# A change to a kernel

A Trainium2 kernel in raw Bass. Each change is traced through the code before it is run; then its result is given, and at the end why.

## The inputs

The reference program's inputs, by name, type and shape:

~~~text
x: float32 [16, 256, 128]
ctx_1024: float32 [16, 1601, 128]
L0_attn_Wq: float32 [128, 128]
L0_attn_bq: float32 [128]
L0_attn_Wk: float32 [128, 128]
L0_attn_bk: float32 [128]
L0_attn_Wv: float32 [128, 128]
L0_attn_bv: float32 [128]
L0_attn_Wo: float32 [128, 128]
L0_attn_bo: float32 [128]
L0_xattn_prefix_k: float32 [10, 128]
L0_xattn_prefix_v: float32 [10, 128]
L0_ffn_wg: float32 [64, 128]
L0_ffn_shared_w1: float32 [768, 128]
L0_ffn_shared_w2: float32 [128, 384]
L0_ffn_expert_w1: float32 [64, 768, 128]
L0_ffn_expert_w2: float32 [64, 128, 384]
~~~

## The kernel

This version passes the check below. Parts that the changes do not touch are left out, as marked.

~~~python
from contextlib import ExitStack
import numpy as np
import concourse.bass as bass
from concourse import mybir
F32 = mybir.dt.float32
BF16 = mybir.dt.bfloat16
I32 = mybir.dt.int32
ALU = mybir.AluOpType
ACT = mybir.ActivationFunctionType
AX = mybir.AxisListType
P = 128
BATCHES, SEQ, DIM = 16, 256, 128
TOKENS = BATCHES * SEQ
TILES = TOKENS // P
CTX, PREFIX = 1601, 10
KEYS = CTX + PREFIX
KCH = -(-KEYS // P)
KLAST = KEYS - (KCH - 1) * P
CLAST = CTX - (KCH - 1) * P
EXPERTS, TOPK, CAP, FFN = 64, 8, 160, 384
FCH = FFN // P
SLOTS = EXPERTS * CAP
HALF = CAP // 2
SPARE = CAP
ZROWS = 76
ROW = DIM + EXPERTS + 1
EPS = 1e-5
STEP = 4
RING = 8
BANK = 512
CHOSEN = 16384
FLOAT_EPS = float(np.finfo(np.float32).eps)
FAR = 1.0e6
EW = 2 * FFN + FCH * DIM
C_ID, C_MASK, C_TRI, C_BASE = 0, P, 2 * P, 3 * P
C_COS = C_BASE + EXPERTS
C_SIN = C_COS + 2 * SEQ
C_END = C_SIN + 2 * SEQ
def constants():
# ... lines 40 to 44 left out
    for w, scale in enumerate((np.float32(DIM) ** -0.5, 1.0)):
# ... lines 46 to 50 left out
    return c
def wait(eng, sem, value):
    if isinstance(value, int) and value <= 0:
        return
    eng.wait_ge(sem, value)
def wait_apart(eng, met, sem, value):
    if isinstance(value, int):
        return wait(eng, sem, value)
    value = eng.to_reg(value)
    eng.wait_ge(met, 1)
    eng.wait_ge(sem, value)
class Chain:
    def __init__(self, eng, sem, item, per):
        self.eng, self.sem, self.base, self.per, self.n = eng, sem, item * per, per, 0
    def __call__(self, instruction, met=None):
        instruction.then_inc(self.sem, 1)
        self.n += 1
        self.need(self.n, met)
    def mark(self, instruction):
        instruction.then_inc(self.sem, 1)
        self.n += 1
        return self.n
    def need(self, n, met=None):
        if met is not None:
            wait_apart(self.eng, met, self.sem, self.base + n)
        else:
            self.eng.wait_ge(self.sem, self.base + n)
    def end(self):
        assert self.n == self.per, (self.n, self.per)
def decoder_layer(nc, x, ctxT, ctxN, preT, preV, wqkvo, bcol, bo, wgT, sw, ew, cst, out):
    slots = nc.dram_tensor("slots", [SLOTS, ROW], F32, kind="Internal").ap()
    acc1 = nc.dram_tensor("acc1", [TOKENS + SPARE, DIM], F32, kind="Internal").ap()
    es = ExitStack()
    with es:
        def sb(name, shape, dt=F32):
            return es.enter_context(nc.sbuf_tensor(name, shape, dt))
        def sem(name):
            return es.enter_context(nc.semaphore(name))
        X = sb("X", [P, TILES, DIM])
        x3T = sb("x3T", [P, TOKENS])
        C = sb("C", [P, C_END])
        ident = C[:, C_ID:C_ID + P]
        W = sb("W", [P, 6, DIM])
        bias = sb("bias", [P, 5])
        bo_all = sb("bo_all", [P, DIM])
        WG = sb("WG", [P, EXPERTS])
        SW = sb("SW", [P, EW])
        mhalf = sb("mhalf", [P, 2 * STEP])
        tri = sb("tri", [P, P], BF16)
        ones = sb("ones", [P, P], BF16)
        chosen = sb("chosen", [P, P], BF16)
        maskb = sb("maskb", [P, P], BF16)
        identb = sb("identb", [P, P], BF16)
        st1 = sb("st1", [P, 4, 6])
        mv1 = sb("mv1", [P, 4, 2])
        rs1 = sb("rs1", [P, 4])
        vv1 = sb("vv1", [P, 4])
        bv_all = sb("bv_all", [P, P])
        xn = sb("xn", [P, 4, DIM])
        xnT = sb("xnT", [P, 2, SEQ])
        rc = sb("rc", [P, 2, 2 * SEQ])
        rsn = sb("rsn", [P, 2, 2 * SEQ])
        qk = sb("qk", [P, 2, 2 * SEQ])
        v1 = sb("v1", [P, STEP, SEQ])
        pr = sb("pr", [P, 2, 3 * P])
        nm1 = sb("nm1", [P, 2, 2])
        sm1 = sb("sm1", [P, STEP, 2])
# ... lines 118 to 120 left out
        KT = sb("KT", [P, 2, KEYS])
        V = sb("V", [P, 2, KCH, DIM])
# ... lines 123 to 152 left out
        before = sb("before", [P, 2, EXPERTS], BF16)
# ... lines 154 to 161 left out
        o3 = pe2f[:, FCH * BANK:FCH * BANK + 2 * BANK].rearrange("p (a n c) -> p a n c", a=2, n=4)
        g3 = pTf[:, 0:2 * FCH * BANK].rearrange("p (a j c) -> p a j c", a=2, j=FCH)
        EWT = sb("EWT", [P, STEP, EW])
# ... lines 165 to 167 left out
        xeT = sb("xeT", [P, 2, CAP])
        sil4 = sb("sil4", [P, 2, FCH * CAP])
        g4 = sb("g4", [P, 2, FCH * CAP])
        yT = sb("yT", [P, 2, CAP])
        yr = sb("yr", [HALF, STEP, 2, DIM])
        ps = es.enter_context(nc.psum_tensor("ps", [P, 8, BANK], F32))
        s_x0 = sem("s_x0")
        s_x1 = sem("s_x1")
        s_attn = sem("s_attn")
        s_ffn = sem("s_ffn")
        s_bvw = sem("s_bvw")
        s_kvfix = sem("s_kvfix")
        s_blank = sem("s_blank")
        s_tok0 = sem("s_tok0")
        s_fill = sem("s_fill")
        s_ready = sem("s_ready")
        s_poolc = sem("s_poolc")
        a_x = sem("a_x")
        a_stats = sem("a_stats")
        a_rstd = sem("a_rstd")
        a_xn = sem("a_xn")
        a_xnTp = sem("a_xnTp")
        a_xnT = sem("a_xnT")
        a_qkp = sem("a_qkp")
        a_vp = sem("a_vp")
        a_rope = sem("a_rope")
        a_qk = sem("a_qk")
        a_v = sem("a_v")
        a_sc = sem("a_sc")
# ... lines 197 to 202 left out
        a_oT = sem("a_oT")
        a_outp = sem("a_outp")
        a_x1 = sem("a_x1")
# ... lines 206 to 227 left out
        b_x3T = sem("b_x3T")
        b_lg = sem("b_lg")
        b_lmax = sem("b_lmax")
        b_lexp = sem("b_lexp")
        b_mask = sem("b_mask")
        b_rank = sem("b_rank")
        b_rkd = sem("b_rkd")
# ... lines 235 to 239 left out
        d_gate = sem("d_gate")
        d_up = sem("d_up")
        d_sil = sem("d_sil")
        d_g = sem("d_g")
        d_y = sem("d_y")
        d_o = sem("d_o")
        d_st = [sem("d_st0"), sem("d_st1")]
# ... lines 247 to 257 left out
        e_y = sem("e_y")
        e_add = [sem("e_add0"), sem("e_add1")]
        f_add = sem("f_add")
        def tile_of(t):
            return X[:, bass.ds(t, 1), :].rearrange("p a c -> p (a c)")
        block = es.enter_context(nc.Block())
        @block.sync
        def _(sp):
            xt = x.rearrange("(n p) c -> p n c", p=P)
            first = 2 * STEP
            sp.dma_start(X[:, 0:first, :], xt[:, 0:first, :]).then_inc(s_x0, 16)
            sp.dma_start(C[:, :], cst).then_inc(s_attn, 16)
            sp.dma_start(W[:, :, :], wqkvo).then_inc(s_attn, 16)
            sp.dma_start(bias[:, :], bcol).then_inc(s_attn, 16)
            sp.dma_start(bo_all[:, :], bo.to_broadcast([P, DIM])).then_inc(s_attn, 16)
            sp.dma_start(X[:, first:TILES, :], xt[:, first:TILES, :]).then_inc(s_x1, 16)
            sp.dma_start(WG[:, :], wgT).then_inc(s_ffn, 16)
            sp.dma_start(SW[:, :], sw).then_inc(s_ffn, 16)
            for p in range(2):
                sp.dma_start(KT[:, p, CTX:KEYS], preT).then_inc(s_kvfix, 16)
                sp.dma_start(V[CLAST:KLAST, p, KCH - 1, :], preV).then_inc(s_kvfix, 16)
            def load_ctx(b, p, after):
                if after:
                    sp.wait_ge(b_sc, 4 * (b - 1))
                sp.dma_start(KT[:, p, 0:CTX], ctxT[b]).then_inc(k_in[p], 16)
                if after:
                    sp.wait_ge(b_pv, 2 * (b - 1))
                whole = (KCH - 1) * P
                src = ctxN[b]
                sp.dma_start(V[:, p, 0:KCH - 1, :], src[0:whole, :].rearrange("(n p) c -> p n c", p=P))\
                    .then_inc(v_in[p], 16)
                sp.dma_start(V[0:CLAST, p, KCH - 1, :], src[whole:CTX, :]).then_inc(v_in[p], 16)
# ... lines 290 to 292 left out
            for h in range(2):
                sp.dma_start(slots.rearrange("(n h p) c -> h p n c", h=2, p=HALF)[h],
                             blank[:, h, :].unsqueeze(1).to_broadcast([HALF, EXPERTS, ROW])).then_inc(s_fill, 16)
            rest = (TOKENS + SPARE) // ZROWS
            sp.dma_start(acc1.rearrange("(n p) c -> p n c", p=ZROWS),
# ... lines 298 to 300 left out
            with sp.Fori(1, BATCHES // 2) as k:
                for p in range(2):
                    load_ctx(2 * k + p, p, True)
            def load_expert(e, i, after):
                if after:
                    sp.wait_ge(e_yTp, e - STEP + 1)
                sp.dma_start(EWT[:, i, :], ew[e]).then_inc(w_in[i], 16)
            def load_rows(e, i):
                sp.dma_start(er[:, i, :, :], slots[bass.ds(e * CAP, CAP), :].rearrange("(h p) c -> p h c", h=2))\
                    .then_inc(r_in[i], 16)
            for i in range(STEP):
                load_expert(i, i, False)
            ov = out[0:TOKENS, :].rearrange("(n p) c -> p n c", p=P)
            with sp.Fori(0, TOKENS // BANK // 2) as k:
                for p in range(2):
                    sp.wait_ge(d_o, 2 * k + p + 1)
                    sp.dma_start(ov[:, bass.ds(8 * k + 4 * p, 4), :], o3[:, p, :, :]).then_inc(d_st[p], 16)
            for i in range(RING):
                sp.wait_ge(b_scat[i], 16 * (TOPK * TILES // RING + 1))
            for i in range(STEP):
                load_rows(i, i)
            with sp.Fori(1, EXPERTS // STEP) as k:
                for i in range(STEP):
                    load_expert(k * STEP + i, i, True)
                    sp.wait_ge(e_xTp, (k - 1) * STEP + i + 1)
                    sp.wait_ge(e_row, (k - 1) * STEP + i + 1)
                    load_rows(k * STEP + i, i)
        @block.gpsimd
        def _(pool):
            last_slot, last_row = pool.to_reg(SLOTS - 1), pool.to_reg(TOKENS + SPARE - 1)
            pool.memset(ones[:, :], 1.0)
            pool.memset(mhalf[:, :], -0.5).then_inc(a_norm2, 1)
            pool.memset(before[:, :, :], 0.0).then_inc(s_poolc, 1)
            pool.memset(blank[:, :, :], 0.0).then_inc(s_poolc, 1)
            pool.wait_ge(s_poolc, 2)
            pool.iota(blank[:, :, ROW - 1:ROW].bitcast(I32), pattern=[[HALF, 2], [0, 1]], base=TOKENS,
                      channel_multiplier=1).then_inc(s_blank, 1)
            pool.iota(tok0[:, :], pattern=[[P, RING]], base=-P * RING, channel_multiplier=1).then_inc(s_tok0, 1)
            pool.wait_ge(s_tok0, 1)
            for i in range(RING):
                pool.dma_start(rows[:, i, ROW - 1:ROW].bitcast(I32), tok0[:, i:i + 1]).then_inc(b_scat[i], 16)
            def period(b, r, k, lo, hi):
                if lo <= -2:
                    n = 2 * (r % 2)
                    pool.wait_ge(a_stats, b + 3)
                    pool.tensor_tensor(rs1[:, n:n + 2], vv1[:, n:n + 2], mhalf[:, 0:2], ALU.pow).then_inc(a_rstd, 1)
                if lo <= -1 <= hi:
                    if isinstance(b, int) and b == -1:
                        pool.wait_ge(s_bvw, 3)
                    pool.wait_ge(a_xn, b + 2)
                    xb = X[:, bass.ds(2 * (b + 1), 2), :]
                    pool.tensor_tensor(xb, xb, bo_all[:, :].unsqueeze(1).to_broadcast([P, 2, DIM]), ALU.add)\
                        .then_inc(a_x, 1)
                if lo <= 0 <= hi:
                    pool.wait_ge(a_rope, 2 * b + 2)
                    wait(pool, a_sc, b - 1)
                    pool.tensor_tensor(qk[:, r % 2, :], rc[:, r % 2, :], rsn[:, r % 2, :], ALU.add).then_inc(a_qk, 1)
                if r == STEP - 1 and lo <= 4 <= hi:
                    wait_apart(pool, s_blank, a_stats2, b - 3)
                    pool.tensor_scalar(ms2[:, :], mv2[:, :, 0], -1.0, None, ALU.mult).then_inc(a_neg2, 1)
                    rs = rs2[:, bass.ds(2 * (b - 7), 2 * STEP)]
                    pool.tensor_tensor(rs, vv2[:, :], mhalf[:, :], ALU.pow).then_inc(a_rstd2, 1)
                    pool.wait_ge(a_neg2, k)
                    pool.wait_ge(a_rstd2, k)
                    pool.tensor_tensor(nm2[:, bass.ds(2 * (b - 7), 2 * STEP)], ms2[:, :], rs, ALU.mult)\
                        .then_inc(a_norm2, 1)
            periods(pool, period, BATCHES, 2, 4)
            def scatter(t, r, ks):
                wait_apart(pool, s_blank, b_idx, t + 1)
                for k in ks:
                    pool.indirect_dma_start(slots, bass.IndirectOffsetOnAxis(ap=idx[:, r, k:k + 1], axis=0),
                                            rows[:, r, :], None, bounds_check=last_slot, oob_is_err=False)\
                        .then_inc(b_scat[r], 16)
            def period(t, r, floor, lo, hi):
                if lo <= 4 <= hi:
                    scatter(t - 4, (r - 4) % RING, range(TOPK))
            pool.wait_ge(s_fill, 64)
            tiles(pool, period)
            def add(e, i, k):
                if not (isinstance(e, int) and e < 2):
                    pool.wait_ge(e_add[i % 2], 32 * (2 * k + i // 2))
                wait_apart(pool, s_blank, e_y, e + 1)
                for h in range(2):
                    acc = out if i % 2 == 0 else acc1
                    pool.indirect_dma_start(
                        acc, bass.IndirectOffsetOnAxis(ap=tok4[:, i, h:h + 1].bitcast(I32), axis=0),
                        yr[:, i, h, :], None, bounds_check=last_row, oob_is_err=True,
                        compute_op=ALU.add).then_inc(e_add[i % 2], 16)
            for p in range(2):
                pool.wait_ge(d_st[p], 16 * (TOKENS // BANK // 2))
            for i in range(STEP):
                add(i, i, 0)
# ... lines 393 to 395 left out
            for p in range(2):
                pool.wait_ge(e_add[p], 32 * (EXPERTS // 2))
            pool.dma_start(out[0:TOKENS, :].rearrange("(p r) c -> p (r c)", p=P),
                           acc1[0:TOKENS, :].rearrange("(p r) c -> p (r c)", p=P),
# ... lines 400 to 402 left out
        def _(pe):
            pe.wait_ge(s_attn, 4 * 16)
            mm, tr = pe.matmul, pe.transpose
            pe.wait_ge(s_bvw, 1)
            mm(ps[:, 6, 0:DIM], bv_all[:, :], W[:, 5, :], start=True, stop=True).then_inc(s_bvw, 1)
            pe.wait_ge(s_ready, 1)
            def period(b, r, k, lo, hi):
                p, o = r % 2, 1 - r % 2
                if isinstance(b, int) and b == 0:
                    pe.wait_ge(s_bvw, 3)
                if lo <= 0 <= hi:
                    pe.wait_ge(a_xnT, b + 1)
                    wait(pe, a_rope, 2 * b)
                    for w in range(2):
                        for i in range(2):
                            last = mm(ps[:, w, i * SEQ:(i + 1) * SEQ], W[:, 2 * w + i, :], xnT[:, p, :],
                                      start=True, stop=True)
                        last.then_inc(a_qkp, 1)
                    wait(pe, a_v, b)
                    for i in range(2):
                        last = mm(ps[:, 2, i * P:(i + 1) * P], xnT[:, p, i * P:(i + 1) * P], W[:, 4, :],
                                  start=True, stop=True)
                    last.then_inc(a_vp, 1)
                if lo <= -1 <= hi:
                    pe.wait_ge(a_xn, b + 2)
                    wait(pe, a_xnT, b + 1)
                    for i in range(2):
                        last = tr(ps[:, 7, i * P:(i + 1) * P], xn[:, 2 * o + i, :], ident)
                    last.then_inc(a_xnTp, 1)
                if lo <= 1 <= hi:
                    pe.wait_ge(a_qk, b)
                    wait(pe, a_exp, b - 1)
                    for q0, c0, width in ((0, 0, P), (P, P, SEQ)):
                        mm(ps[:, 3, c0:c0 + width], qk[:, o, q0:q0 + P], qk[:, o, SEQ:SEQ + width],
                           start=True, stop=False)
                        last = mm(ps[:, 3, c0 + q0:c0 + q0 + P], identb[:, :], maskb[:, :], start=False, stop=True)
                    last.then_inc(a_sc, 1)
                if lo <= 2 <= hi:
                    pe.wait_ge(a_exp, b - 1)
                    wait(pe, a_prT, b - 2)
                    for i in range(3):
                        last = tr(ps[:, 4, i * P:(i + 1) * P], pr[:, p, i * P:(i + 1) * P], ident)
                    last.then_inc(a_prTp, 1)
                if lo <= 3 <= hi:
                    pe.wait_ge(a_prT, b - 2)
                    pe.wait_ge(a_v, b - 2)
                    wait(pe, a_oT, b - 3)
                    v = v1[:, (r + 1) % STEP, :]
                    mm(ps[:, 5, 0:SEQ], v[:, 0:P], prT[:, o, 0:SEQ], start=True, stop=False)
                    mm(ps[:, 5, P:SEQ], v[:, P:SEQ], prT[:, o, SEQ:3 * P], start=False, stop=True).then_inc(a_oTp, 1)
                if lo <= 4 <= hi:
                    pe.wait_ge(a_oT, b - 3)
                    if isinstance(b, int):
                        wait(pe, a_x1, b - 4)
                    for i in range(2):
                        last = mm(ps[:, 6, i * P:(i + 1) * P], oT[:, p, i * P:(i + 1) * P], W[:, 5, :],
                                  start=True, stop=True)
                    last.then_inc(a_outp, 1)
            periods(pe, period, BATCHES, 2, 4)
            def period(t, r, floor, lo, hi):
                if isinstance(t, int) and t == 1:
                    pe.wait_ge(a_x1, BATCHES)
                p, o = r % 2, 1 - r % 2
                batch = (r // 2) % 2
                before_batch = ((r - 1) // 2) % 2
                def scores(half):
                    for i in range(2 * half, 2 * half + 2):
                        c0, c1 = i * BANK, min(KEYS, (i + 1) * BANK)
                        last = mm(ps[:, i, 0:c1 - c0], q2T[:, p, :], KT[:, batch, c0:c1], start=True, stop=True)
                    last.then_inc(b_sc, 1)
                def transposed(gr):
                    wait(pe, b_exp, t)
                    if gr == 1:
                        wait(pe, b_pTd, t - 1)
                    if gr == 2:
                        wait(pe, b_pTa, t)
                    if gr == 3:
                        wait(pe, b_pTb, t)
                    for n in range(4 * gr, min(KCH, 4 * gr + 4)):
                        w = P if n < KCH - 1 else KLAST
                        last = tr(ps[0:w, 4 + gr % 2, (n % 4) * P:(n % 4 + 1) * P], pe2[:, o, n * P:n * P + w], ident)
                    last.then_inc(b_pTp, 1)
                def values(n0, n1):
                    for n in range(n0, n1):
                        w = P if n < KCH - 1 else KLAST
                        last = mm(ps[:, 6, 0:DIM], pT[0:w, o, n * P:(n + 1) * P], V[0:w, before_batch, n, :],
                                  start=(n == 0), stop=(n == KCH - 1))
                    return last
                if lo <= 4 <= hi:
                    wait(pe, b_mask, t - 3)
                    wait(pe, b_lexp, t - 3)
                    mm(ps[:, 7, 0:EXPERTS], tri[:, :], mask[:, p, :], start=True, stop=False)
                    mm(ps[:, 7, 0:EXPERTS], chosen[:, :], mask[:, p, :], start=False, stop=False)
                    mm(ps[:, 7, 0:EXPERTS], ones[:, :], before[:, p, :], start=False, stop=True).then_inc(b_rank, 1)
                if lo <= 0 <= hi:
                    wait(pe, b_q2T, t + 1)
# ... lines 499 to 502 left out
                if lo <= 3 <= hi:
                    wait(pe, b_x3n, t - 2)
                    wait(pe, b_rkd, t - 3)
                    tr(ps[:, 7, 0:P], rows[:, (r - 3) % RING, 0:DIM], ident).then_inc(b_x3Tp, 1)
                if lo <= 1 <= hi:
                    transposed(0)
                    transposed(1)
                if lo <= 3 <= hi:
                    wait(pe, b_x3T, t - 2)
                    mm(ps[:, 7, 0:EXPERTS], x3s[:, o, :], WG[:, :], start=True, stop=True).then_inc(b_lg, 1)
                if lo <= 0 <= hi:
                    scores(1)
# ... lines 515 to 531 left out
                    values(8, KCH).then_inc(b_pv, 1)
            for used in (a_v, a_exp, a_prT):
                pe.wait_ge(used, BATCHES)
            pe.wait_ge(a_rope, 2 * BATCHES)
            pe.wait_ge(s_kvfix, 64)
            pe.wait_ge(s_ffn, 2 * 16)
            pe.wait_ge(s_poolc, 2)
            pe.wait_ge(s_ready, 2)
            tiles(pe, period)
            def up3(c, p):
                for j in range(FCH):
                    if not (isinstance(c, int) and c == 0):
                        pe.wait_ge(d_g, 3 * c - FCH + j + 1)
                    for bank, f, s in ((3 + j, FFN + j * P, d_gate), (j, j * P, d_up)):
                        mm(ps[:, bank, :], SW[:, f:f + P], x3T[:, bass.ds(c * BANK, BANK)],
                           start=True, stop=True).then_inc(s, 1)
            def down3(c, p):
                pe.wait_ge(d_g, 3 * c + 3)
                if not (isinstance(c, int) and c < 2):
                    pe.wait_ge(d_o, c - 1)
                for i in range(4):
                    for j in range(FCH):
                        last = mm(ps[:, 6 + p, i * P:(i + 1) * P], g3[:, p, j, i * P:(i + 1) * P],
                                  SW[:, 2 * FFN + j * DIM:2 * FFN + (j + 1) * DIM],
                                  start=(j == 0), stop=(j == FCH - 1))
                last.then_inc(d_y, 1)
            pe.wait_ge(b_x3T, TILES)
            pe.wait_ge(b_lexp, TILES)
            pe.wait_ge(b_rkd, TILES)
            up3(0, 0)
            up3(1, 1)
            down3(0, 0)
            def two3(k):
                for p in range(2):
                    up3(2 * k + p, p)
                    down3(2 * k + p - 1, 1 - p)
            two3(1)
            with pe.Fori(2, TOKENS // BANK // 2) as k:
                two3(k)
            down3(TOKENS // BANK - 1, 1)
            def step(e, i, k, lo, hi):
                p = i % 2
                if lo <= 0 <= hi:
                    pe.wait_ge(e_xT, e + 1)
                    pe.wait_ge(w_in[i], 16 * (k + 1))
                    if not (isinstance(e, int) and e < 2):
                        pe.wait_ge(e_g, e - 1)
                    for f0, bank in ((FFN, 3), (0, 1)):
                        for j in range(FCH):
                            last = mm(ps[:, bank + p, j * CAP:(j + 1) * CAP], EWT[:, i, f0 + j * P:f0 + (j + 1) * P],
                                      xeT[:, p, :], start=True, stop=True)
                        last.then_inc(e_h, 1)
                if lo <= -1 <= hi:
                    i1 = (i + 1) % STEP
                    pe.wait_ge(r_in[i1], 16 * (k + 1 + (i + 1) // STEP))
                    if not (isinstance(e, int) and e < 0):
                        pe.wait_ge(e_xT, e + 1)
                    for h in range(2):
                        last = tr(ps[:, 0, h * HALF:(h + 1) * HALF], er[:, i1, h, 0:DIM], ident[0:HALF, 0:HALF])
                    last.then_inc(e_xTp, 1)
                if lo <= 1 <= hi:
                    pe.wait_ge(e_g, e)
                    if not (isinstance(e, int) and e < 2):
                        pe.wait_ge(e_yT, e - 1)
                    w = EWT[:, (i - 1) % STEP, 2 * FFN:]
                    for j in range(FCH):
                        last = mm(ps[:, 5, 0:CAP], w[:, j * DIM:(j + 1) * DIM], g4[:, 1 - p, j * CAP:(j + 1) * CAP],
                                  start=(j == 0), stop=(j == FCH - 1))
                    last.then_inc(e_yTp, 1)
                if lo <= 2 <= hi:
                    pe.wait_ge(e_yT, e - 1)
                    if not (isinstance(e, int) and e < 3):
                        pe.wait_ge(e_y, e - 2)
                    for h in range(2):
                        last = tr(ps[0:HALF, 6, h * P:(h + 1) * P], yT[:, p, h * HALF:(h + 1) * HALF], ident)
                    last.then_inc(e_yp, 1)
            pe.wait_ge(d_o, TOKENS // BANK)
            periods(pe, step, EXPERTS, 1, 2)
        @block.scalar
        def _(act):
            def period(b, r, k, lo, hi):
                p, o = r % 2, 1 - r % 2
                if lo <= 0 <= hi:
                    act.wait_ge(a_vp, b + 1)
                    act.activation(v1[:, r, :], ps[:, 2, 0:SEQ], ACT.Copy).then_inc(a_v, 1)
                if lo <= -1 <= hi:
                    act.wait_ge(a_xnTp, b + 2)
                    act.activation(xnT[:, o, :], ps[:, 7, 0:SEQ], ACT.Copy).then_inc(a_xnT, 1)
                if lo <= 2 <= hi:
                    act.wait_ge(a_prTp, b - 1)
                    act.activation(prT[:, p, :], ps[:, 4, 0:3 * P], ACT.Copy).then_inc(a_prT, 1)
                if lo <= 1 <= hi:
                    act.wait_ge(a_max, b)
                    for i, (c0, c1) in enumerate(((0, P), (P, 3 * P))):
                        last = act.activation(pr[:, o, c0:c1], ps[:, 3, c0:c1], ACT.Exp, bias=nm1[:, o, i:i + 1],
                                              accum_out=sm1[:, (r - 1) % STEP, i:i + 1])
                    last.then_inc(a_exp, 1)
                if lo <= 3 <= hi:
                    act.wait_ge(a_oTp, b - 2)
                    act.activation(oT[:, o, :], ps[:, 5, 0:SEQ], ACT.Copy).then_inc(a_oT, 1)
            periods(act, period, BATCHES, 2, 4)
            def period(t, r, floor, lo, hi):
                p, o = r % 2, 1 - r % 2
                if isinstance(t, int) and t in (-1, 3):
                    act.wait_ge(a_norm2, 2 if t < 0 else BATCHES // STEP + 1)
                if lo <= -1 <= hi:
                    wait(act, b_q2Tp, t)
                    act.activation(q2n[:, o, :], tile_of(t + 1), ACT.Identity, bias=nm2[:, bass.ds(t + 1, 1)],
                                   scale=rs2[:, bass.ds(t + 1, 1)]).then_inc(b_q2n, 1)
                if lo <= 3 <= hi:
                    wait(act, b_x3Tp, t - 2)
                    act.activation(x3s[:, o, :], ps[:, 7, 0:P], ACT.Copy)
                    act.activation(x3T[:, bass.ds((t - 3) * P, P)], ps[:, 7, 0:P], ACT.Copy).then_inc(b_x3T, 1)
                def taken(gr, s):
                    wait(act, b_pTp, 4 * (t - 1) + gr + 1)
                    wait(act, b_pv, t - 2)
                    act.activation(pT[:, o, gr * BANK:(gr + 1) * BANK], ps[:, 4 + gr % 2, :], ACT.Copy).then_inc(s, 1)
                if lo <= 1 <= hi:
                    taken(0, b_pTa)
                    taken(1, b_pTb)
                if lo <= 3 <= hi:
                    wait(act, b_lmax, t - 2)
                    act.activation(gt[:, o, :], ps[:, 7, 0:EXPERTS], ACT.Exp, bias=nlm[:, o:o + 1],
                                   accum_out=gsum[:, o:o + 1]).then_inc(b_lexp, 1)
                if lo <= 1 <= hi:
                    taken(2, b_pTc)
                if lo <= 0 <= hi:
                    wait(act, b_max, t + 1)
                    wait(act, b_pTp, 4 * (t - 1))
                    act.activation(pe2[:, p, :], ps[:, 0:4, :].rearrange("p a b -> p (a b)")[:, 0:KEYS], ACT.Exp,
                                   bias=nmx[:, p:p + 1], accum_out=sm2[:, r % 4:r % 4 + 1]).then_inc(b_exp, 1)
                if lo <= -1 <= hi:
                    wait(act, b_q2Tp, t + 2)
                    act.activation(q2T[:, o, :], ps[:, 4, 0:P], ACT.Copy).then_inc(b_q2T, 1)
            tiles(act, period)
            def silu3(c):
                for j in range(FCH):
                    act.wait_ge(d_gate, 3 * c + j + 1)
                    if not (isinstance(c, int) and c == 0):
                        act.wait_ge(d_g, 3 * c - FCH + j + 1)
                    act.activation(sil3[:, j, :], ps[:, 3 + j, :], ACT.Silu).then_inc(d_sil, 1)
            silu3(0)
            with act.Fori(1, TOKENS // BANK) as c:
                silu3(c)
            def step(e, i, k, lo, hi):
                p = i % 2
                if lo <= 0 <= hi:
                    act.wait_ge(e_h, 2 * e + 1)
                    act.activation(sil4[:, p, :], ps[:, 3 + p, 0:FCH * CAP], ACT.Silu).then_inc(e_sil, 1)
                if lo <= -1 <= hi:
                    act.wait_ge(e_xTp, e + 2)
                    act.activation(xeT[:, 1 - p, :], ps[:, 0, 0:CAP], ACT.Copy).then_inc(e_xT, 1)
                if lo <= 1 <= hi:
                    act.wait_ge(e_yTp, e)
                    if not (isinstance(e, int) and e < 3):
                        act.wait_ge(e_yp, e - 2)
                    act.activation(yT[:, 1 - p, :], ps[:, 5, 0:CAP], ACT.Copy).then_inc(e_yT, 1)
            periods(act, step, EXPERTS, 1, 2)
        @block.vector
        def _(dve):
            def period(b, r, k, lo, hi):
                p, o = r % 2, 1 - r % 2
                ln1, ln2 = Chain(dve, a_c1, b + 2, 2), Chain(dve, a_c2, b - 4, 2)
                if isinstance(b, int) and b == 0:
                    dve.tensor_copy(tri[:, :], C[:, C_TRI:C_TRI + P])
                    dve.tensor_scalar(chosen[:, :], ident, float(CHOSEN), None, ALU.mult).then_inc(s_ready, 1)
                if lo <= -1 <= hi:
                    dve.wait_ge(a_rstd, b + 2)
                    wait(dve, a_xnTp, b)
                    for i in range(2):
                        n = 2 * o + i
                        last = dve.tensor_scalar(xn[:, n, :], tile_of(2 * (b + 1) + i), mv1[:, n, 0:1],
                                                 rs1[:, n:n + 1], ALU.subtract, ALU.mult)
                    last.then_inc(a_xn, 1)
                if lo <= -2:
                    if isinstance(b, int) and b == STEP - 2:
                        dve.wait_ge(s_x1, 16)
                    for i in range(2):
                        last = dve.bn_stats(st1[:, 2 * p + i, :], tile_of(2 * (b + 2) + i))
                    n_st1 = ln1.mark(last)
                def rotated(w):
                    cols = slice(w * SEQ, (w + 1) * SEQ)
                    dve.wait_ge(a_qkp, 2 * b + w + 1)
                    if w == 0:
                        wait(dve, a_qk, b - 1)
                    for i, (dst, tab) in enumerate(((rc, C_COS), (rsn, C_SIN))):
                        last = dve.scalar_tensor_tensor(dst[:, p, cols], ps[:, w, i * SEQ:(i + 1) * SEQ],
                                                        bias[:, 2 * w + i:2 * w + i + 1],
                                                        C[:, tab + w * SEQ:tab + (w + 1) * SEQ], ALU.add, ALU.mult)
                    last.then_inc(a_rope, 1)
                if lo <= 0 <= hi:
                    rotated(0)
                if lo <= -2:
                    ln1.need(n_st1, s_x0)
                    for i in range(2):
                        last = dve.bn_aggr(mv1[:, 2 * p + i, :], st1[:, 2 * p + i, :])
                    n_mv1 = ln1.mark(last)
                if lo <= 0 <= hi:
                    rotated(1)
                if lo <= -2:
                    ln1.need(n_mv1)
                    dve.tensor_scalar(vv1[:, 2 * p:2 * p + 2], mv1[:, 2 * p:2 * p + 2, 1], EPS, None, ALU.add)\
                        .then_inc(a_stats, 1)
                if isinstance(b, int) and b == -2:
                    dve.wait_ge(s_attn, 4 * 16)
                    dve.tensor_copy(bv_all[:, :], bias[:, 4:5].to_broadcast([P, P])).then_inc(s_bvw, 1)
                    dve.tensor_copy(maskb[:, :], C[:, C_MASK:C_MASK + P])
                    dve.tensor_copy(identb[:, :], ident).then_inc(s_ready, 1)
                    dve.wait_ge(s_bvw, 2)
                    dve.tensor_tensor(bo_all[:, :], bo_all[:, :], ps[:, 6, 0:DIM], ALU.add).then_inc(s_bvw, 1)
                if lo <= 1 <= hi:
# ... lines 743 to 772 left out
            periods(dve, period, BATCHES, 2, 4)
            def period(t, r, floor, lo, hi):
                p, o = r % 2, 1 - r % 2
                now, last, prev, third, fourth = (lo <= lag <= hi for lag in range(5))
# ... lines 777 to 781 left out
                def newton_a():
                    x3.need(x3.n)
                    x3.mark(dve.scalar_tensor_tensor(a, y, vh, y, ALU.mult, ALU.mult))
                def newton_y():
                    x3.need(x3.n)
                    x3.mark(dve.scalar_tensor_tensor(y, a, 1.5, y, ALU.add, ALU.mult))
                if fourth:
                    wait(dve, b_rank, t - 3)
                    dve.tensor_scalar(over[:, :], ps[:, 7, 0:EXPERTS], float(CHOSEN + CAP), FAR, ALU.is_ge, ALU.mult)
                    dve.tensor_tensor(slot[:, :], ps[:, 7, 0:EXPERTS], C[:, C_BASE:C_BASE + EXPERTS], ALU.add)\
                        .then_inc(b_rkd, 1)
                if prev:
                    wait(dve, b_pv, t - 1)
                    dve.scalar_tensor_tensor(tile_of(t - 2), ps[:, 6, 0:DIM], ri2[:, p:p + 1], tile_of(t - 2),
                                             ALU.mult, ALU.add).then_inc(b_x2, 1)
                if fourth:
                    wait(dve, b_rkd, t - 3)
                    sl.mark(dve.tensor_tensor(slot[:, :], slot[:, :], over[:, :], ALU.add))
                if prev:
# ... lines 801 to 808 left out
                if fourth:
                    sl.need(sl.n)
                    dve.tensor_scalar(idx[:, row4, :], slot8[:, :], -1.0 - CHOSEN, None, ALU.add).then_inc(b_idx, 1)
                if prev:
                    x3.need(x3.n)
# ... lines 814 to 840 left out
                if third:
                    wait_apart(dve, s_ready, b_lexp, t - 2)
                    n_top = rt.mark(dve.max(top[:, o, :], gt[:, o, :]))
                if prev:
# ... lines 845 to 856 left out
                if now:
                    mc.need(n_max)
                    dve.tensor_reduce(nmx[:, p:p + 1], mx[:, p, 0:2], AX.X, ALU.max, negate=True).then_inc(b_max, 1)
                if last:
                    wait(dve, b_pv, t - 2)
                    wait(dve, b_pTp, 4 * (t - 1) + 4)
                    dve.tensor_copy(pT[0:KLAST, o, 3 * BANK:3 * BANK + P], ps[0:KLAST, 5, 0:P]).then_inc(b_pTd, 1)
                if prev:
                    x3.need(x3.n)
                    dve.tensor_scalar(rows[:, row2, 0:DIM], tile_of(t - 2), mv3[:, p, 0:1], y,
                                      ALU.subtract, ALU.mult).then_inc(b_x3n, 1)
                if third:
                    rt.need(n_mask)
# ... lines 870 to 881 left out
            def mul3(c, p):
                for j in range(FCH):
                    dve.wait_ge(d_sil, 3 * c + j + 1)
                    dve.wait_ge(d_up, 3 * c + j + 1)
                    if not (isinstance(c, int) and c < 2):
                        dve.wait_ge(d_y, c - 1)
                    dve.tensor_tensor(g3[:, p, j, :], sil3[:, j, :], ps[:, j, :], ALU.mult).then_inc(d_g, 1)
            def sum3(c, p):
                dve.wait_ge(d_y, c + 1)
                if not (isinstance(c, int) and c < 2):
                    dve.wait_ge(d_st[p], 16 * (c // 2))
                dve.tensor_tensor(o3[:, p, :, :].rearrange("p a c -> p (a c)"), ps[:, 6 + p, :],
                                  X[:, bass.ds(4 * c, 4), :].rearrange("p a c -> p (a c)"), ALU.add).then_inc(d_o, 1)
            mul3(0, 0)
            mul3(1, 1)
            sum3(0, 0)
            def two3(k):
                for p in range(2):
                    mul3(2 * k + p, p)
                    c = 2 * k + p - 1
                    dve.wait_ge(d_y, c + 1)
                    wait(dve, d_st[1 - p], 16 * (k - 1 + p))
                    dve.tensor_tensor(o3[:, 1 - p, :, :].rearrange("p a c -> p (a c)"), ps[:, 7 - p, :],
                                      X[:, bass.ds(4 * c, 4), :].rearrange("p a c -> p (a c)"), ALU.add)\
                        .then_inc(d_o, 1)
            two3(1)
            with dve.Fori(2, TOKENS // BANK // 2) as k:
                two3(k)
            sum3(TOKENS // BANK - 1, 1)
            def step(e, i, k, lo, hi):
                p = i % 2
                if lo <= 0 <= hi:
                    dve.wait_ge(e_sil, e + 1)
                    dve.wait_ge(e_h, 2 * e + 2)
                    if not (isinstance(e, int) and e < 2):
                        dve.wait_ge(e_yTp, e - 1)
                    dve.tensor_tensor(g4[:, p, :], sil4[:, p, :], ps[:, 1 + p, 0:FCH * CAP], ALU.mult).then_inc(e_g, 1)
                if lo <= 2 <= hi:
                    i2 = (i + 2) % STEP
                    dve.wait_ge(e_yp, e - 1)
                    dve.wait_ge(e_row, e - 1)
                    gate = gate4[:, i2, :].unsqueeze(2).to_broadcast([HALF, 2, DIM])
                    dve.tensor_tensor(yr[:, i2, :, :], ps[0:HALF, 6, 0:2 * DIM].rearrange("p (h c) -> p h c", h=2),
                                      gate, ALU.mult).then_inc(e_y, 1)
                if lo <= 0 <= hi:
                    if not (isinstance(e, int) and e < STEP):
                        dve.wait_ge(e_add[p], 32 * (2 * k + i // 2 - 1))
                    dve.wait_ge(r_in[i], 16 * (k + 1))
                    dve.tensor_copy(tok4[:, i, :], er[:, i, :, ROW - 1])
                    dve.tensor_copy(gate4[:, i, :], er[:, i, :, bass.ds(e + DIM, 1)].rearrange("p h a -> p (h a)"))\
                        .then_inc(e_row, 1)
            periods(dve, step, EXPERTS, 1, 2)
def periods(eng, period, items, ahead, behind):
    def bounds(t):
        return max(-ahead, t - items + 1), min(t, behind)
    for t in range(-ahead, STEP):
        period(t, t % STEP, t // STEP, *bounds(t))
    with eng.Fori(1, items // STEP - 1) as k:
        for r in range(STEP):
            period(k * STEP + r, r, k, -ahead, behind)
    for t in range(items - STEP, items + behind):
        period(t, t % STEP, t // STEP, *bounds(t))
def tiles(eng, period):
    def peeled(t):
        period(t, t % RING, lambda lag, n: (t - lag) // n, max(-1, t - TILES + 1), min(t, 4))
    start, turns = 4, (TILES - 5) // RING
    for t in range(-1, start):
        peeled(t)
    with eng.Fori(0, turns) as k:
        for i in range(RING):
            period(k * RING + start + i, (start + i) % RING,
                   lambda lag, n, i=i: k * (RING // n) + (start + i - lag) // n, -1, 4)
    for t in range(start + turns * RING, TILES + 4):
        peeled(t)
def kernel(x, ctx_1024, L0_attn_Wq, L0_attn_bq, L0_attn_Wk, L0_attn_bk, L0_attn_Wv, L0_attn_bv, L0_attn_Wo,
# ... lines 957 to 960 left out
    def lay(a):
        return np.ascontiguousarray(a)
    def packed(w1, w2):
        lead = w1.shape[:-2]
        a = np.swapaxes(w1, -1, -2)
        b = np.swapaxes(w2, -1, -2).reshape(*lead, FCH, P, DIM)
        b = np.moveaxis(b, -3, -2).reshape(*lead, P, FCH * DIM)
        return lay(np.concatenate([a, b], axis=-1))
# ... lines 969 to 987 left out
    args = [nc.dram_tensor(n, a.shape, mybir.dt.from_np(a.dtype), kind="ExternalInput").ap() for n, a in arrays.items()]
    out = nc.dram_tensor("out", [TOKENS + SPARE, DIM], F32, kind="ExternalOutput").ap()
# ... lines 990 to 993 left out
~~~

## The check

Each version is built for the chip and then run in the instruction-level simulator with its race detector on. The run must end, and the outputs must be finite and agree with the reference within bounds. A version can fail by a data race, a semaphore race, a deadlock, NaN or inf, wrong values, a read of memory that it has not written, or a refusal by the build. The simulator fills memory that was never written with NaN and refuses most reads of bytes that still belong to an earlier tile. The race detector takes semaphore waits and drains, with what follows from them, as order. Queue order serves between TensorE's matmuls and transposes, except in the row-tile case below; on another engine it does not order a compute instruction's write after an earlier compute instruction's read, whatever the distance. It also counts as data races, when nothing orders them, two engines on one PSUM bank and 32-partition quadrant, reads included; two matmuls from different row tiles of one tiling mode into one bank and quadrant; and two Pool instructions in which different Q7 cores both read or both write the same 16 partitions, the cores being counted from each operand's start partition. A wait on an engine's compute instruction covers its earlier compute instructions. Most reads of SBUF or PSUM bytes last written under another tensor's name are refused, padding included.

## Change 1, to the kernel above

~~~diff
--- before.py
+++ after.py
@@ -105,6 +105,8 @@
         mv1 = sb("mv1", [P, 4, 2])
         rs1 = sb("rs1", [P, 4])
         vv1 = sb("vv1", [P, 4])
+        ng1 = sb("ng1", [P, 4])
+        mr1 = sb("mr1", [P, 4])
         bv_all = sb("bv_all", [P, P])
         xn = sb("xn", [P, 4, DIM])
         xnT = sb("xnT", [P, 2, SEQ])
@@ -174,6 +176,7 @@
         s_x0 = sem("s_x0")
         s_x1 = sem("s_x1")
         s_attn = sem("s_attn")
+        s_rot = sem("s_rot")
         s_ffn = sem("s_ffn")
         s_bvw = sem("s_bvw")
         s_kvfix = sem("s_kvfix")
@@ -184,6 +187,7 @@
         s_poolc = sem("s_poolc")
         a_x = sem("a_x")
         a_stats = sem("a_stats")
+        a_pow = sem("a_pow")
         a_rstd = sem("a_rstd")
         a_xn = sem("a_xn")
         a_xnTp = sem("a_xnTp")
@@ -264,12 +268,13 @@
         @block.sync
         def _(sp):
             xt = x.rearrange("(n p) c -> p n c", p=P)
-            first = 2 * STEP
+            first = 4
             sp.dma_start(X[:, 0:first, :], xt[:, 0:first, :]).then_inc(s_x0, 16)
-            sp.dma_start(C[:, :], cst).then_inc(s_attn, 16)
+            sp.dma_start(C[:, 0:C_COS], cst[:, 0:C_COS]).then_inc(s_attn, 16)
             sp.dma_start(W[:, :, :], wqkvo).then_inc(s_attn, 16)
             sp.dma_start(bias[:, :], bcol).then_inc(s_attn, 16)
             sp.dma_start(bo_all[:, :], bo.to_broadcast([P, DIM])).then_inc(s_attn, 16)
+            sp.dma_start(C[:, C_COS:C_END], cst[:, C_COS:C_END]).then_inc(s_rot, 16)
             sp.dma_start(X[:, first:TILES, :], xt[:, first:TILES, :]).then_inc(s_x1, 16)
             sp.dma_start(WG[:, :], wgT).then_inc(s_ffn, 16)
             sp.dma_start(SW[:, :], sw).then_inc(s_ffn, 16)
@@ -311,14 +316,19 @@
             for i in range(STEP):
                 load_expert(i, i, False)
             ov = out[0:TOKENS, :].rearrange("(n p) c -> p n c", p=P)
-            with sp.Fori(0, TOKENS // BANK // 2) as k:
+            def store(c, p):
+                sp.wait_ge(d_o, c + 1)
+                sp.dma_start(ov[:, bass.ds(4 * c, 4), :], o3[:, p, :, :]).then_inc(d_st[p], 16)
+            chunks = TOKENS // BANK
+            with sp.Fori(0, chunks // 2 - 1) as k:
                 for p in range(2):
-                    sp.wait_ge(d_o, 2 * k + p + 1)
-                    sp.dma_start(ov[:, bass.ds(8 * k + 4 * p, 4), :], o3[:, p, :, :]).then_inc(d_st[p], 16)
+                    store(2 * k + p, p)
             for i in range(RING):
                 sp.wait_ge(b_scat[i], 16 * (TOPK * TILES // RING + 1))
             for i in range(STEP):
                 load_rows(i, i)
+            for p in range(2):
+                store(chunks - 2 + p, p)
             with sp.Fori(1, EXPERTS // STEP) as k:
                 for i in range(STEP):
                     load_expert(k * STEP + i, i, True)
@@ -343,7 +353,9 @@
                 if lo <= -2:
                     n = 2 * (r % 2)
                     pool.wait_ge(a_stats, b + 3)
-                    pool.tensor_tensor(rs1[:, n:n + 2], vv1[:, n:n + 2], mhalf[:, 0:2], ALU.pow).then_inc(a_rstd, 1)
+                    pool.tensor_tensor(rs1[:, n:n + 2], vv1[:, n:n + 2], mhalf[:, 0:2], ALU.pow).then_inc(a_pow, 1)
+                    pool.wait_ge(a_pow, b + 3)
+                    pool.tensor_tensor(mr1[:, n:n + 2], ng1[:, n:n + 2], rs1[:, n:n + 2], ALU.mult).then_inc(a_rstd, 1)
                 if lo <= -1 <= hi:
                     if isinstance(b, int) and b == -1:
                         pool.wait_ge(s_bvw, 3)
@@ -459,7 +471,15 @@
                                   start=True, stop=True)
                     last.then_inc(a_outp, 1)
             periods(pe, period, BATCHES, 2, 4)
+            def up3(c, j):
+                if not (isinstance(c, int) and c == 0):
+                    pe.wait_ge(d_g, 3 * c - FCH + j + 1)
+                for bank, f, s in ((3 + j, FFN + j * P, d_gate), (j, j * P, d_up)):
+                    mm(ps[:, bank, :], SW[:, f:f + P], x3T[:, bass.ds(c * BANK, BANK)],
+                       start=True, stop=True).then_inc(s, 1)
             def period(t, r, floor, lo, hi):
+                if isinstance(t, int) and t > TILES:
+                    up3(0, t - TILES - 1)
                 if isinstance(t, int) and t == 1:
                     pe.wait_ge(a_x1, BATCHES)
                 p, o = r % 2, 1 - r % 2
@@ -538,13 +558,6 @@
             pe.wait_ge(s_poolc, 2)
             pe.wait_ge(s_ready, 2)
             tiles(pe, period)
-            def up3(c, p):
-                for j in range(FCH):
-                    if not (isinstance(c, int) and c == 0):
-                        pe.wait_ge(d_g, 3 * c - FCH + j + 1)
-                    for bank, f, s in ((3 + j, FFN + j * P, d_gate), (j, j * P, d_up)):
-                        mm(ps[:, bank, :], SW[:, f:f + P], x3T[:, bass.ds(c * BANK, BANK)],
-                           start=True, stop=True).then_inc(s, 1)
             def down3(c, p):
                 pe.wait_ge(d_g, 3 * c + 3)
                 if not (isinstance(c, int) and c < 2):
@@ -555,20 +568,6 @@
                                   SW[:, 2 * FFN + j * DIM:2 * FFN + (j + 1) * DIM],
                                   start=(j == 0), stop=(j == FCH - 1))
                 last.then_inc(d_y, 1)
-            pe.wait_ge(b_x3T, TILES)
-            pe.wait_ge(b_lexp, TILES)
-            pe.wait_ge(b_rkd, TILES)
-            up3(0, 0)
-            up3(1, 1)
-            down3(0, 0)
-            def two3(k):
-                for p in range(2):
-                    up3(2 * k + p, p)
-                    down3(2 * k + p - 1, 1 - p)
-            two3(1)
-            with pe.Fori(2, TOKENS // BANK // 2) as k:
-                two3(k)
-            down3(TOKENS // BANK - 1, 1)
             def step(e, i, k, lo, hi):
                 p = i % 2
                 if lo <= 0 <= hi:
@@ -598,6 +597,8 @@
                         last = mm(ps[:, 5, 0:CAP], w[:, j * DIM:(j + 1) * DIM], g4[:, 1 - p, j * CAP:(j + 1) * CAP],
                                   start=(j == 0), stop=(j == FCH - 1))
                     last.then_inc(e_yTp, 1)
+                if isinstance(e, int) and e == 2:
+                    pe.wait_ge(d_o, TOKENS // BANK)
                 if lo <= 2 <= hi:
                     pe.wait_ge(e_yT, e - 1)
                     if not (isinstance(e, int) and e < 3):
@@ -605,12 +606,37 @@
                     for h in range(2):
                         last = tr(ps[0:HALF, 6, h * P:(h + 1) * P], yT[:, p, h * HALF:(h + 1) * HALF], ident)
                     last.then_inc(e_yp, 1)
-            pe.wait_ge(d_o, TOKENS // BANK)
-            periods(pe, step, EXPERTS, 1, 2)
+            pe.wait_ge(b_x3T, TILES)
+            pe.wait_ge(b_lexp, TILES)
+            pe.wait_ge(b_rkd, TILES)
+            def ups(c):
+                for j in range(FCH):
+                    up3(c, j)
+            def two3(k):
+                for p in range(2):
+                    ups(2 * k + p)
+                    down3(2 * k + p - 1, 1 - p)
+            ups(1)
+            down3(0, 0)
+            two3(1)
+            with pe.Fori(2, TOKENS // BANK // 2) as k:
+                two3(k)
+            pe.wait_ge(d_g, FCH * (TOKENS // BANK - 1) + 1)
+            step(-1, STEP - 1, -1, -1, -1)
+            down3(TOKENS // BANK - 1, 1)
+            periods(pe, step, EXPERTS, 1, 2, first=0)
         @block.scalar
         def _(act):
             def period(b, r, k, lo, hi):
                 p, o = r % 2, 1 - r % 2
+                if lo <= -1 <= hi:
+                    act.wait_ge(a_rstd, b + 2)
+                    wait(act, a_xnTp, b)
+                    for i in range(2):
+                        n = 2 * o + i
+                        last = act.activation(xn[:, n, :], tile_of(2 * (b + 1) + i), ACT.Identity,
+                                              bias=mr1[:, n:n + 1], scale=rs1[:, n:n + 1])
+                    last.then_inc(a_xn, 1)
                 if lo <= 0 <= hi:
                     act.wait_ge(a_vp, b + 1)
                     act.activation(v1[:, r, :], ps[:, 2, 0:SEQ], ACT.Copy).then_inc(a_v, 1)
@@ -695,16 +721,8 @@
                 if isinstance(b, int) and b == 0:
                     dve.tensor_copy(tri[:, :], C[:, C_TRI:C_TRI + P])
                     dve.tensor_scalar(chosen[:, :], ident, float(CHOSEN), None, ALU.mult).then_inc(s_ready, 1)
-                if lo <= -1 <= hi:
-                    dve.wait_ge(a_rstd, b + 2)
-                    wait(dve, a_xnTp, b)
-                    for i in range(2):
-                        n = 2 * o + i
-                        last = dve.tensor_scalar(xn[:, n, :], tile_of(2 * (b + 1) + i), mv1[:, n, 0:1],
-                                                 rs1[:, n:n + 1], ALU.subtract, ALU.mult)
-                    last.then_inc(a_xn, 1)
                 if lo <= -2:
-                    if isinstance(b, int) and b == STEP - 2:
+                    if isinstance(b, int) and b == 0:
                         dve.wait_ge(s_x1, 16)
                     for i in range(2):
                         last = dve.bn_stats(st1[:, 2 * p + i, :], tile_of(2 * (b + 2) + i))
@@ -719,6 +737,8 @@
                                                         bias[:, 2 * w + i:2 * w + i + 1],
                                                         C[:, tab + w * SEQ:tab + (w + 1) * SEQ], ALU.add, ALU.mult)
                     last.then_inc(a_rope, 1)
+                if isinstance(b, int) and b == 0:
+                    dve.wait_ge(s_rot, 16)
                 if lo <= 0 <= hi:
                     rotated(0)
                 if lo <= -2:
@@ -730,6 +750,8 @@
                     rotated(1)
                 if lo <= -2:
                     ln1.need(n_mv1)
+                    wait(dve, a_rstd, b + 1)
+                    dve.tensor_scalar(ng1[:, 2 * p:2 * p + 2], mv1[:, 2 * p:2 * p + 2, 0], -1.0, None, ALU.mult)
                     dve.tensor_scalar(vv1[:, 2 * p:2 * p + 2], mv1[:, 2 * p:2 * p + 2, 1], EPS, None, ALU.add)\
                         .then_inc(a_stats, 1)
                 if isinstance(b, int) and b == -2:
@@ -931,10 +953,10 @@
                     dve.tensor_copy(gate4[:, i, :], er[:, i, :, bass.ds(e + DIM, 1)].rearrange("p h a -> p (h a)"))\
                         .then_inc(e_row, 1)
             periods(dve, step, EXPERTS, 1, 2)
-def periods(eng, period, items, ahead, behind):
+def periods(eng, period, items, ahead, behind, first=None):
     def bounds(t):
         return max(-ahead, t - items + 1), min(t, behind)
-    for t in range(-ahead, STEP):
+    for t in range(-ahead if first is None else first, STEP):
         period(t, t % STEP, t // STEP, *bounds(t))
     with eng.Fori(1, items // STEP - 1) as k:
         for r in range(STEP):
~~~

### Trace

1. Hunks in order.
- New SBUF `ng1`, `mr1` ([P,4] each); semaphores `s_rot`, `a_pow`.
- SP: first X load is 4 tiles; C is split at `C_COS`, with the tables on `s_rot`.
- SP: `store` runs chunks 0..5, then the `b_scat` waits, `load_rows`, then chunks 6 and 7.
- Pool: pow increments `a_pow`; a new multiply writes `mr1` and increments `a_rstd`.
- PE: `up3(c, j)` is moved; chunk 0 runs at tile periods t=33..35. `step(-1)` is moved before the last `down3`, and the `d_o` wait to e==2.
- ACT: takes over the `xn` write.
- DVE: loses `xn`; the `s_x1` wait moves to b==0; a `s_rot` wait, an `a_rstd` wait and the `ng1` write are added.
- `periods` gains `first`.

2. X load. `bn_stats` reads tiles `2 * (b + 2) + i`: b=-2 gives 0,1; b=-1 gives 2,3; b=0 gives 4,5. The new wait on `s_x1` stands before the b=0 reads. ACT and Pool reach X only through `a_stats`, so they inherit it. The first `s_x0` wait on DVE is not printed; its target, 16, is unaffected.

3. C split. `s_attn` still gets four DMAs (C front, W, bias, bo_all), and the waits ask for 64. Mask, tri, base and ident all lie below `C_COS`. The tables are read only in `rotated`, first at b=0, after `dve.wait_ge(s_rot, 16)`. Closed.

4. Pool counts. At b the batch is b+2. The pow makes `a_pow` equal b+3, and `pool.wait_ge(a_pow, b + 3)` stands before `rs1` is read; b=-2 gives 1. `ng1` is written before the `vv1` instruction that increments `a_stats`, and a wait on that covers it. All operands are SBUF fp32, start at partition 0 and are legal on Pool; each core stays on its own partitions.

5. Is `rs1`/`mr1` overwritten under ACT? Batch b+2 reuses batch b's columns. ACT's read of batch b makes `a_xn` equal b+1. Pool's previous period executed `pool.wait_ge(a_xn, b + 2)` with b-1, which is b+1. At b=0 it waited for 1. Closed by that line. The removed DVE order is therefore not needed.

6. Is `ng1` or `vv1` overwritten under Pool? DVE waits `a_rstd` ≥ b+1, which is batch b's multiply, itself behind batch b's pow. At b=-2 and -1 the wait is skipped and the columns are fresh; at b=0 it asks for 1. `mv1` is rewritten by `bn_aggr` after DVE reads of two periods earlier, and queue order does not serve there. `ln1.need(n_st1, s_x0)` waits on a later DVE instruction and so covers those reads. `st1` is likewise covered by the previous period's `ln1.need(n_mv1)`.

7. ACT `xn`. It writes pair o for batch b+1; the old occupant is batch b-1, whose transpose makes `a_xnTp` equal b, the awaited value. Its inputs come behind `a_rstd` ≥ b+2. Pool adds `bo_all` to those X tiles only after `a_xn` ≥ b+2. Identity with [P,1] bias and scale is a form this kernel uses in its second normalization. The Trainium skill's ScalarE page gives `func(scale * in + bias)`, here x·rstd − mean·rstd, equal to the old value up to rounding.

8. Can ACT's early wait form a cycle? ACT at period b needs Pool's period b-1 first block, hence DVE's stats of b-1, hence `rotated` of b-1. That needs PE's lag 0 of b-1 with `a_xnT` ≥ b and `a_v` ≥ b-1, both made in ACT's period b-2. `a_xnTp` ≥ b comes from PE's period b-2. DVE's new wait needs Pool's period b-2. No cycle among printed lines.

9. Do omitted DVE lines (743-772) lean on the removed waits? One candidate is `mv2`/`vv2` reuse after Pool's group at b=15. The old `a_rstd` waits ended at b=14, so reuse at b=16 already needed its own wait in the shared body. Other dependence is not visible.

10. Early `up3(0, j)`. The last peeled periods run t=28..35, so j is 0,1,2 at t=33,34,35: banks 3/0, 4/1, 5/2. Banks 0-3 were last read by tile 31's max and exp; at t=32 `transposed` waited `b_exp` ≥ 32, and exp follows `b_max`. Banks 4 and 5 were last read by the `b_pTc` and `b_pTd` copies of tile 31. `values(8, KCH)` at t=32 consumes those copies; its waits are in omitted lines 515-531, but that data dependence needs them in either version. Later periods use banks 6 and 7 only. `x3T` columns 0:512 need four tiles, and PE has long passed `b_x3T` ≥ 4. SW is behind `s_ffn`.

11. Does chunk 0's early signal free `g3` too soon? `g3` overlays pT. DVE writes it after `d_up` ≥ 1, from a matmul following tile 31's `values`; the Trainium skill's TensorE page says matmuls complete in program order. pT's writers are covered through PE. `o3` overlays pe2 and follows `d_y`. `sil3`'s declaration is omitted; ACT writes it after `d_gate` ≥ 1, itself after the last pe2 transpose. If it is the part before `o3`, that suffices.

12. FFN order. `ups(1)` waits `d_g` ≥ 1,2,3; `two3(1)` and k=2,3 cover chunks 2..7 with `down3` 1..6. The tail wait is 3·7+1 = 22, so DVE has finished bank 0 of chunk 7 before `step(-1)` transposes into it. `step(-1, 3, -1, -1, -1)` matches the old first call; `r_in[0]` target is 16·(−1+1+1)=16. `down3(7)` then waits `d_g` ≥ 24, freeing banks 1-5 for experts: ACT's silu reads precede `d_g` through `d_sil`. Bank 6 is first written at e=2, after `d_o` ≥ 8. Bank 7 is unused by experts. `first=0` avoids a second `step(-1)`.

13. Could SP and PE deadlock? PE's `step(-1)` needs `load_rows(0)`, which needs stores 0..5, hence `d_o` ≥ 6: `down3(5)`, issued in `two3(3)`. DVE's chunk 6 waits `d_st[0]` ≥ 48 (stores 0,2,4), chunk 7 waits `d_st[1]` ≥ 48 (stores 1,3,5). Neither needs stores 6 or 7. The `b_scat` target 16·33 depends on scatters, which do not wait on stores. Stores 6 and 7 then bring each `d_st` to 64, which Pool's adds await. SP issues them before its expert loop. Closed.

14. Does the earlier `load_rows` clash? It writes `er`, whose declaration is omitted. Slots are complete through `b_scat`. No printed overlay ties `er` to `o3` or `g3`.

15. Weighing. No fault appears. The riskiest new access is the transpose into bank 0 ahead of the last `down3`, closed by `pe.wait_ge(d_g, FCH * (TOKENS // BANK - 1) + 1)`; next is ACT's `rs1`/`mr1` read, closed by Pool's `a_xn` wait. The residual risk lies in omitted lines. The forecast is a pass.

Verdict before the run: it passes the check (chance of passing: 88 in 100).

### Result

The version failed with a data race.

~~~text
PsumBankConflict: PSUM bank conflict (core 0): PE WRITE(ps) and the earlier DVE READ(ps) both use PSUM bank 6, partitions 0-31, and nothing orders them: the earlier instruction is DVE instruction #81 and engine PE is only synchronized with DVE instructions through #78.
Prior Instruction I-3766 : DVE TensorScalarPtr out=[dt.float32@X_set:R[DVE_tmp_3764][[4096, 128], [1, 128]]] in=[dt.float32@ps_set+3200:[[4096, 128], [1, 128]], dt.float32@ri1_set+1:[[8, 128], [1, 1]], dt.float32@X_set:R[DVE_tmp_3764][[4096, 128], [1, 128]]] op0=AluOpType.mult reverse0=False op1=AluOpType.add reverse1=False apply_transpose=False is_tensor_scalar_addr=False is_scalar_tensor_tensor=True is_tensor_tensor_scan=False negate_second_output=False  update:S[a_x1]++1
Current Instruction I-906 :  PE Matmult wait:S[a_oT]>=R[PE_tmp_856] out=[dt.float32@ps_set+3072:[[4096, 128], [1, 128]]] in=[dt.float32@W_set+640:[[768, 128], [1, 128]], dt.float32@oT_set+256:[[512, 128], [1, 128]]] start_tensor_calc=True stop_tensor_calc=True tile_size=(128, 128) tile_position=(0, 0) 
~~~

## Trying a fix

The message names a PE matmul, `I-906`, writing bank 6 behind a wait on `a_oT`, and DVE's earlier read of bank 6, #81, which increments `a_x1`; PE is synchronized with DVE only through #78. In PE's lag 4, `wait(pe, a_x1, b - 4)` stands under `isinstance(b, int)`, so the loop leaves it out. Before the change `pe.wait_ge(a_xn, b + 2)` met DVE's `xn` write at the start of its period b, behind all of DVE period b-1. Moving that write to ACT set the fault off: `a_xn` now reaches DVE only through `a_rstd` and `a_stats`, up to period b-1's `vv1` write, before the read of batch b-5. A repair must order that read before the matmul in looped periods too. Waiting on `a_x1` does so directly and keeps `xn` on ACT.

~~~diff
--- before.py
+++ after.py
@@ -465,6 +465,5 @@
                 if lo <= 4 <= hi:
                     pe.wait_ge(a_oT, b - 3)
-                    if isinstance(b, int):
-                        wait(pe, a_x1, b - 4)
+                    wait(pe, a_x1, b - 4)
                     for i in range(2):
                         last = mm(ps[:, 6, i * P:(i + 1) * P], oT[:, p, i * P:(i + 1) * P], W[:, 5, :],
~~~

The looped matmul of batch b-4 now follows the read of batch b-5, which makes `a_x1` equal b-4. At b=4 the wait asks for 0. The unrolled tail already uses this count, and that read needs only earlier PE output, so no cycle appears. Banks 0 to 5 and 7 keep their own waits. Risks are a register-held wait for 0, and faults hidden in omitted lines or in the earlier `load_rows`; a pass remains likely. Chance of passing: 82 in 100.

The patched version passed the check.

The run confirms that the `a_x1` wait closes the race and that a wait for 0 at b=4 is accepted; the patched version was not run on a chip. It cures the fault for that matmul and undoes no part of the change. "only through `a_rstd` and `a_stats`" is false: ACT's earlier `a_max` wait also reaches DVE. "needs only earlier PE output" is false too: the read's instruction takes `ri1` and X. The read's place is in left-out lines.

## Why change 1 failed

The deciding rule, from the check, is bank and quadrant: disjoint columns of one bank still conflict across engines. Queue order on PE says nothing of DVE.

Before the change the matmul was protected by cover that `pe.wait_ge(a_xn, b + 2)` gave as a side effect. In ACT's hands that increment also follows `a_max` ≥ b-1, which DVE makes in the omitted lines, likely in period b-1 too; the report shows that no route reaches the read.

On a chip, overlap would do harm: the Trainium skill's PSUM page has a TensorE write and VectorE read on one bank and quadrant raise `PSUM_COLLISION`, with wrong read data.

The trace in hindsight. Step 5 went wrong in scope: "The removed DVE order is therefore not needed." It had tested only Pool's reuse of `rs1` and `mr1`. Step 7 traced ACT's inputs and targets, and step 9 asked only whether omitted DVE lines leaned on removed waits. No step visited PE's `pe.wait_ge(a_xn, b + 2)` as cover for something else, nor the attention-phase matmul into bank 6.

The printed code points to it, though the place of `a_max` relative to the `a_x1` read is in omitted lines. `if isinstance(b, int):` guards the only `a_x1` wait in that period, so loop trips must get their order elsewhere. The DVE period prints nothing that increments `a_x1` up to `a_stats`, so that read stands after it. Following the new chain for b=5 gives `a_xn` ≥ 7, `a_rstd` ≥ 7, `a_stats` ≥ 7, DVE period 4, short of batch 0's read.

Step 15's "No fault appears" is therefore false, and it ranked the wrong accesses as riskiest. The recounted numbers in steps 4, 5, 6, 12 and 13 hold.

To carry over. When a semaphore's increment moves to another engine, take every remaining wait on it and list which earlier instructions of the old engine it covered. Look first at loop trips where an explicit wait is kept only for `isinstance(b, int)`.
